# A change to a kernel

A Trainium2 kernel in raw Bass. Each change is traced through the code before it is run; then its result is given, and at the end why.

## The inputs

The reference program's inputs, by name, type and shape:

~~~text
x: float32 [1250, 512]
src: int32 [20000]
dst: int32 [20000]
L0_gnn_W: float32 [512, 512]
L0_gnn_a: float32 [1024, 1]
L0_gnn_base_w: float32 [512, 512]
L0_gnn_spline_w: float32 [512, 512, 8]
L1_gnn_W: float32 [3, 512, 512]
L1_gnn_b: float32 [3, 512]
L1_gnn_gamma: float32 [3, 512]
L1_gnn_beta: float32 [3, 512]
~~~

## The kernel

This version passes the check below. Parts that the changes do not touch are left out, as marked.

~~~python
from contextlib import ExitStack
import concourse.bass as bass
from concourse import mybir
F32 = mybir.dt.float32
F32R = mybir.dt.float32r
F16 = mybir.dt.float16
I32 = mybir.dt.int32
ALU = mybir.AluOpType
ACT = mybir.ActivationFunctionType
AX = mybir.AxisListType.X
P = 128
N = 1250
D = 512
E = 20000
LAYERS = 3
NT = -(-N // P)
NP = NT * P
DC = D // P
NG = 3
G = 418
NGP = NG * G
TAIL = N - (NT - 1) * P
LASTG = N - (NG - 1) * G
HALF = NP // 2
HB = HALF // 2
SUB = P // 2
STEPS = NP // SUB
WIN = 10
CHUNKS = 160
WINDOWS = CHUNKS // WIN
EP = CHUNKS * P
NO_NODE = 4096
ROWS = 125
ROWLEN = E // ROWS
SPL = 8
KB = SPL + 1
BLK = DC * D
INV_STEP = 2.5
LEAK = 0.2
EPS = 1e-5
PAIR = 2
UNITS = KB * DC // PAIR
SUNITS = SPL * DC // PAIR
RING = 6
EARLY = 2
AHEAD = 4
YB = 4
def build(nc, x, xT, src_c, dst_c, dst_flat, W, a, wk, gwT, gvec, outT):
    x1_dram = nc.dram_tensor("x1_scratch", (D, N), F32, kind="Internal").ap()
    with ExitStack() as ctx:
        def sem(name):
            return ctx.enter_context(nc.semaphore(name))
        base = 16512
        used = {}
        def at(name, col, shape, dt):
            size = 1
            for s in shape:
                size *= s
            size = size * (2 if dt == F16 else 4)
            used[name] = (col, col + -(-size // 4))
            return nc.alloc_sbuf_tensor_at(name, [P, *shape], dt, offset=base + 4 * col)
        Z1, Z2, Z3, Z4, Z5 = 0, 12800, 31232, 36352, 50432
        CT = at("CT", Z1, [NT, NP], F16)
        C16 = at("C16", Z1 + 6400, [NT, NP], F16)
        Wat = at("Wat", Z1, [DC, D], F32)
        abc = at("abc", Z1 + 2048, [2, D], F32)
        XT = at("XT", Z1, [DC, NGP], F32)
        CF = at("CF", Z1, [NT, NP], F32R)
        WKf = at("WKf", Z2, [KB, BLK], F32)
        WKh = at("WKh", Z2, [KB, 2, BLK], F16)
        XH = at("XH", Z2, [DC, NP], F32R)
        XL = at("XL", Z2 + 5120, [DC, NP], F32R)
        GWf = at("GWf", Z2 + 10240, [DC, D], F32)
        GWH = at("GWH", Z2 + 12288, [DC, D], F32R)
        GWL = at("GWL", Z2 + 14336, [DC, D], F32R)
        C9 = at("C9", Z2 + 16384, [NP], F16)
        XR = at("XR", Z2, [DC, NGP], F32)
        hx = at("hx", Z3, [NT, D], F32)
        EX = at("EX", Z3, [3, NP], F32)
        EX1 = at("EX1", Z3 + 3 * NP, [NP], F32)
        AGG = at("AGG", Z3, [DC, NGP], F32)
        Z = at("Z", Z3, [DC, NGP], F32)
        hH = at("hH", Z4, [NT, D], F16)
        hL = at("hL", Z4 + 2560, [NT, D], F16)
        OS = at("OS", Z4 + 5120, [2, WIN, HALF], F16)
        AL = at("AL", Z4 + 5120, [NT, NP], F16)
        U = at("U", Z4 + 5120, [NP], F32)
        SCR = at("SCR", Z4 + 6400, [NP], F32)
        MSK = at("MSK", Z4 + 7680, [2, NP], F16)
        DG = at("DG", Z4 + 8960, [2, NT, P], F32)
        DG2 = at("DG2", Z4 + 11520, [NT, P], F32)
        OD = at("OD", Z4 + 11520, [2, P, WIN], F16)
        WAB = at("WAB", Z4 + 12800, [2, D], F32)
        PQ = at("PQ", Z4 + 11520, [2, NP], F32)
        WS = at("WS", Z4 + 11520, [2, BLK // 2], F32)
        UC = PAIR * G
# ... lines 97 to 99 left out
        BHL = at("BHL", Z4 + 10 * UC, [RING, 2, PAIR, G], F16)
# ... lines 101 to 105 left out
        YH = at("YH", Z4, [NT, D], F32R)
        YL = at("YL", Z4 + 5120, [NT, D], F32R)
        z5 = [Z5]
        def small(name, shape, dt=F32):
            h = at(name, z5[0], shape, dt)
            z5[0] = -(-used[name][1] // 8) * 8
            return h
# ... lines 113 to 125 left out
        cen = small("cen", [SPL])
        tiny = small("tiny", [2])
        mv = small("mv", [3, NT])
        lnr = small("lnr", [2, NT])
        st = small("st", [2, NT])
        mx = small("mx", [6, NT])
        tmin = small("tmin", [2])
        wss = small("wss", [KB])
        wsc = small("wsc", [4])
        dvc = small("dvc", [NT])
        gpar = small("gpar", [3, LAYERS, DC])
# ... lines 137 to 152 left out
        JC = at("JC", Z4 + 5120, [STEPS, CHUNKS], F32)
        JW = at("JW", Z4 + 2560, [2 * DC, D], F16)
        JH = at("JH", Z4 + 5120, [2 * NT, D], F16)
        dsti2 = at("dsti2", Z4, [CHUNKS], I32)
        rowd = at("rowd", Z4 + 160, [ROWLEN], F32)
        DVD = at("DVD", Z4 + 5120, [NT, P], F32)
        tot = at("tot", Z4 + 320, [4, STEPS + 2], F32)
        RDN = at("RDN", Z4 + 13568, [G], F32)
        bank = ctx.enter_context(nc.psum_tensor("bank", [P, 8, 512], F32))
        WSR = [WS[:, 0, :], WS[:, 1, :], WS3[:, :]]
# ... lines 163 to 172 left out
        gw_in = sem("gw_in")
        gpar_in = sem("gpar_in")
        counts_done = sem("counts_done")
        totals_done = sem("totals_done")
        ctl_set = sem("ctl_set")
        iota_wide = sem("iota_wide")
        window_set = sem("window_set")
        g_window_set = sem("g_window_set")
        onehots = sem("onehots")
        g_onehots = sem("g_onehots")
        g_onehots_used = sem("g_onehots_used")
        sub_counted = sem("sub_counted")
        sub_copied = sem("sub_copied")
        tposed = sem("tposed")
        tposed_out = sem("tposed_out")
        squares = sem("squares")
        degs_done = sem("degs_done")
        degs_out = sem("degs_out")
        ln_rowstd = sem("ln_rowstd")
        dv_diag = sem("dv_diag")
        dvb_set = sem("dvb_set")
        dvc_set = sem("dvc_set")
        ln_inv = sem("ln_inv")
        ln_added = sem("ln_added")
        ln_sqadded = sem("ln_sqadded")
        dv_spread = sem("dv_spread")
        norm_set = sem("norm_set")
        ln_std = sem("ln_std")
        bn_var = sem("bn_var")
        bn_std = sem("bn_std")
        wa_diag = sem("wa_diag")
        wa_spread = sem("wa_spread")
        wa_set = sem("wa_set")
        ln_rows = sem("ln_rows")
        h_rows = sem("h_rows")
        h_high = sem("h_high")
        h_low = sem("h_low")
        t_diag = sem("t_diag")
        t_spread = sem("t_spread")
        t_used = sem("t_used")
        pq_diag = sem("pq_diag")
        pq_spread = sem("pq_spread")
        pq_set = sem("pq_set")
        exps = sem("exps")
        att_f32 = sem("att_f32")
        att_high = sem("att_high")
        att_low = sem("att_low")
        agg_unit = sem("agg_unit")
        agg_out = sem("agg_out")
        rden_set = sem("rden_set")
        xpad_set = sem("xpad_set")
        sumsq_set = sem("sumsq_set")
        sumsq_done = sem("sumsq_done")
        wscale_set = sem("wscale_set")
        wk_scaled = sem("wk_scaled")
        wk_high = sem("wk_high")
        wk_low = sem("wk_low")
        k_abs = sem("k_abs")
        k_clip = sem("k_clip")
        k_sq = sem("k_sq")
        k_cubea = sem("k_cubea")
        k_cubeb = sem("k_cubeb")
        k_val = sem("k_val")
        k_silu = sem("k_silu")
        k_high = sem("k_high")
        k_low = sem("k_low")
        k_used = sem("k_used")
        kan_copied = sem("kan_copied")
        x1_out = sem("x1_out")
        ln_sum = sem("ln_sum")
        ln_dev = sem("ln_dev")
        ln_sqr = sem("ln_sqr")
        ln_var = sem("ln_var")
        ln_y = sem("ln_y")
        x_high = sem("x_high")
        x_low = sem("x_low")
        c9_set = sem("c9_set")
        cf_copied = sem("cf_copied")
        cf_set = sem("cf_set")
        xpads_zero = sem("xpads_zero")
        gw_high = sem("gw_high")
        gw_low = sem("gw_low")
        y_done = sem("y_done")
        y_high = sem("y_high")
        y_low = sem("y_low")
        z_done = sem("z_done")
        z_out = sem("z_out")
        bn_set = sem("bn_set")
        relu_set = sem("relu_set")
        xr_in = sem("xr_in")
        out_set = sem("out_set")
        stored = sem("stored")
        def each(ap, n):
            return bass.AP(ap.tensor, ap.offset, [ap.ap[0], [0, n], ap.ap[1]])
        def wide(ap, m):
            return bass.AP(ap.tensor, ap.offset, [ap.ap[0], ap.ap[1], [0, m]])
        block = ctx.enter_context(nc.Block())
        @block.sync
        def _(sp):
            sp.dma_start(dsti[:, :], dst_c).then_inc(edges_in, 16)
            sp.dma_start(srci[:, :], src_c).then_inc(edges_in, 16)
            sp.dma_start(rowi[0:ROWS, :], bass.AP(dst_flat.tensor, 0, [[ROWLEN, ROWS], [1, ROWLEN + 1]])
                         ).then_inc(edges_in, 16)
            sp.dma_start(Wat[:, :, :], W.rearrange("(c p) o -> p c o", p=P)).then_inc(att_in, 16)
            sp.dma_start(abc[:, :, :].rearrange("p a b -> p (a b)"), bass.AP(a.tensor, 0, [[0, P], [1, 2 * D]])
                         ).then_inc(att_in, 16)
            sp.wait_ge(pads_set, 1)
            sp.dma_start(hx[:, 0:NT - 1, :], x[0:(NT - 1) * P, :].rearrange("(t p) d -> p t d", p=P)).then_inc(x_in, 16)
            sp.dma_start(hx[0:TAIL, NT - 1, :], x[(NT - 1) * P:N, :]).then_inc(x_in, 16)
            for i in range(KB):
                if i >= 1:
                    sp.wait_ge(wk_in, 16 * i)
                sp.dma_start(WKf[:, i, :].rearrange("p (c o) -> p c o", c=DC),
                             wk[i * D:(i + 1) * D, :].rearrange("(c p) o -> p c o", p=P)).then_inc(wk_in, 16)
            sp.dma_start(gpar[:, :, :, :], gvec).then_inc(gpar_in, 16)
            sp.wait_ge(agg_unit, (DC + 1) * NG)
            sp.dma_start(XT[:, :, 0:N], xT.rearrange("(c p) n -> p c n", p=P)).then_inc(xT_in, 16)
            sp.wait_ge(kan_copied, NG + 1)
            sp.dma_start(x1_dram.rearrange("(c p) n -> p c n", p=P), XT[:, :, 0:N]).then_inc(x1_out, 16)
            for l in range(LAYERS):
                if l > 0:
                    sp.wait_ge(gw_low, l)
                else:
                    sp.wait_ge(k_used, NG * UNITS + RING)
                sp.dma_start(GWf[:, :, :], gwT[l].rearrange("(c p) o -> p c o", p=P)).then_inc(gw_in, 16)
            sp.wait_ge(y_done, LAYERS * NT)
            sp.wait_ge(x1_out, 16)
            sp.dma_start(XR[:, :, 0:N], x1_dram.rearrange("(c p) n -> p c n", p=P)).then_inc(xr_in, 16)
            for c in range(DC):
                sp.wait_ge(out_set, c + 1)
                sp.dma_start(outT[c * P:(c + 1) * P, :], Z[:, c, 0:N]).then_inc(stored, 16)
            sp.wait_ge(stored, 16 * DC)
        @block.gpsimd
        def _(pool):
            nc.gpsimd.memset(hx[:, NT - 1, :], 0.0).then_inc(pads_set, 1)
            nc.gpsimd.iota(iota[:, :], pattern=[[1, HALF]], base=0, channel_multiplier=0,
                           allow_small_or_imprecise_dtypes=True).then_inc(consts_set, 1)
            nc.gpsimd.memset(ident[:, :], 0.0)
            pool.drain()
            nc.gpsimd.affine_select(out=ident[:, :], in_=ident[:, :], compare_op=ALU.not_equal, fill=1.0, base=0,
                                    pattern=[[-1, P]], channel_multiplier=1)
            pool.drain()
            nc.gpsimd.tensor_copy(ident16[:, :], ident[:, :]).then_inc(consts_set, 1)
            for t in range(NT):
                pool.wait_ge(h_high, t + 1)
                nc.gpsimd.tensor_tensor(hL[:, t, :], hx[:, t, :], hH[:, t, :], ALU.subtract).then_inc(h_low, 1)
            for j in range(NT):
                pool.wait_ge(att_high, j + 1)
                nc.gpsimd.tensor_tensor(AL[:, j, :], EX[:, j % 3, :], CT[:, j, :], ALU.subtract).then_inc(att_low, 1)
            for n in range(2 * KB):
                pool.wait_ge(wk_scaled, 2 * (n // 2) + 2)
                pool.wait_ge(wk_high, n + 1)
                part = slice(n % 2 * (BLK // 2), (n % 2 + 1) * (BLK // 2))
                nc.gpsimd.tensor_tensor(WKh[:, n // 2, 1, part], WSR[n % 3], WKh[:, n // 2, 0, part], ALU.subtract
                                        ).then_inc(wk_low, 1)
            pool.wait_ge(agg_unit, (DC + 1) * NG)
            nc.gpsimd.memset(XT[:, :, N:NGP], 0.0).then_inc(xpad_set, 1)
            with pool.Fori(0, NG) as g:
                for u in range(SUNITS):
                    pool.wait_ge(k_sq, g * SUNITS + (u + 1))
                    nc.gpsimd.tensor_tensor(kd[:, u % 2, :], kd[:, u % 2, :], kb[:, u % 2, :], ALU.mult
                                            ).then_inc(k_cubeb, 1)
            pool.wait_ge(k_used, NG * UNITS + RING)
            nc.gpsimd.memset(XH[:, :, NGP:NP].bitcast(F32), 0.0).then_inc(xpads_zero, 1)
            nc.gpsimd.memset(XL[:, :, NGP:NP].bitcast(F32), 0.0).then_inc(xpads_zero, 1)
            pool.wait_ge(dvc_set, 1)
            nc.gpsimd.tensor_tensor(DG[:, 0, :, :], each(ident[:, :], NT), wide(dvc[:, :], P), ALU.mult
                                    ).then_inc(dv_diag, 1)
            def split_weights(l):
                pool.wait_ge(gw_high, l + 1)
                nc.gpsimd.tensor_tensor(GWL[:, :, :], GWf[:, :, :], GWH[:, :, :].bitcast(F32), ALU.subtract
                                        ).then_inc(gw_low, 1)
# ... lines 345 to 353 left out
        def _(act):
            act.wait_ge(wa_spread, 1)
            nc.scalar.copy(WAB[:, :, :], bank[:, 4:6, :]).then_inc(wa_set, 1)
            def copy_sub(t, half, n):
                act.wait_ge(sub_counted, n + 2)
                for s in range(2):
                    src = bank[s * SUB:(s + 1) * SUB, 2 * half:2 * half + 2, 0:HB]
                    dst = CT[half * SUB:(half + 1) * SUB, t:t + 1, s * HALF:(s + 1) * HALF]
                    ins = nc.scalar.copy(dst.rearrange("p a (b c) -> p (a b) c", b=2), src)
                ins.then_inc(sub_copied, 1)
            def statistics(t):
                act.wait_ge(x_in, 32)
                act.wait_ge(wa_set, 1)
                for i in range(2):
                    nc.scalar.activation(bank[:, 4 + i, :], hx[:, t + i, :], ACT.Identity, accum_out=mv[:, 0, t + i:t + i + 1])
                act.drain()
                nc.scalar.mul(mv[:, 1, t:t + 2], mv[:, 0, t:t + 2], -1.0 / D)
                act.drain()
                for i in range(2):
                    nc.scalar.activation(bank[:, 4 + i, :], hx[:, t + i, :], ACT.Square, bias=mv[:, 1, t + i:t + i + 1],
                                         accum_out=mv[:, 2, t + i:t + i + 1])
                act.drain()
            def activations(t):
                act.wait_ge(ln_rows, 1)
                for i in (t, t + 1):
                    nc.scalar.activation(hx[:, i, :], hx[:, i, :], ACT.Relu, bias=lnr[:, 1, i:i + 1],
                                         scale=lnr[:, 0, i:i + 1]).then_inc(h_rows, 1)
                for i in (t, t + 1):
                    act.wait_ge(h_rows, i + 1)
                    nc.scalar.copy(hH[:, i, :], hx[:, i, :]).then_inc(h_high, 1)
            for t in range(NT):
                if t < NT // 2:
                    statistics(2 * t)
                else:
                    activations(2 * t - NT)
                for half in range(2):
                    copy_sub(t, half, 2 * t + (half + 1))
                if t == NT // 2 - 1:
                    nc.scalar.activation(lnr[:, 0, :], mv[:, 2, :], ACT.Sqrt, bias=tiny[:, 1:2], scale=1.0 / D
                                         ).then_inc(ln_rowstd, 1)
                if t < KB:
                    act.wait_ge(wk_in, 16 * (t + 1))
                    nc.scalar.activation(bank[:, 4:8, :].rearrange("p b c -> p (b c)"), WKf[:, t, :], ACT.Square,
                                         accum_out=wss[:, t:t + 1]).then_inc(squares, 1)
                    act.wait_ge(squares, t + 1)
            for t in range(NT):
                for b in range(2):
                    act.wait_ge(tposed, 2 * t + b + 1)
                    nc.scalar.copy(C16[:, 5 * b:5 * b + 5, t * P:(t + 1) * P],
                                   bank16[:, 2 * (t % 2) + b, 0:5 * P].rearrange("p (s c) -> p s c", s=5)
                                   ).then_inc(tposed_out, 1)
            act.wait_ge(degs_done, 1)
            nc.scalar.activation(dvc[:, :], bank[:, 0, 0:NT], ACT.Sqrt, bias=1.0).then_inc(degs_out, 1)
            act.wait_ge(sumsq_done, 1)
            nc.scalar.activation(wsc[:, 2:3], bank[:, 7, 0:1], ACT.Sqrt, bias=tiny[:, 0:1]).then_inc(norm_set, 1)
            act.wait_ge(pq_spread, 1)
            nc.scalar.copy(PQ[:, 0, :], bank[:, 0:3, :].rearrange("p b c -> p (b c)")[:, 0:NP])
            act.wait_ge(pq_spread, 2)
            nc.scalar.copy(PQ[:, 1, :], bank[:, 3:6, :].rearrange("p b c -> p (b c)")[:, 0:NP]).then_inc(pq_set, 1)
            act.wait_ge(pq_set, 1)
            act.wait_ge(h_low, NT)
            def exponentials(j):
                if j >= 3:
                    act.wait_ge(att_low, j - 2)
                if j >= 2:
                    act.wait_ge(att_f32, j - 1)
                nc.scalar.activation(EX[:, j % 3, :], PQ[:, 0, :], ACT.Exp, bias=mx[:, 4, j:j + 1])
                nc.scalar.activation(EX2[j % 2], PQ[:, 1, :], ACT.Exp, bias=mx[:, 5, j:j + 1]).then_inc(exps, 1)
            exponentials(0)
            for j in range(NT):
                if j + 1 < NT:
                    exponentials(j + 1)
                act.wait_ge(att_f32, j + 1)
                nc.scalar.copy(CT[:, j, :], EX[:, j % 3, :]).then_inc(att_high, 1)
            act.wait_ge(wscale_set, 1)
            act.wait_ge(att_f32, NT)
            for i in range(KB):
                for n in (2 * i, 2 * i + 1):
                    if n >= 3:
                        act.wait_ge(wk_low, n - 2)
                    part = slice(n % 2 * (BLK // 2), (n % 2 + 1) * (BLK // 2))
                    nc.scalar.mul(WSR[n % 3], WKf[:, i, part], wsc[:, 0:1]).then_inc(wk_scaled, 1)
                for n in (2 * i, 2 * i + 1):
                    act.wait_ge(wk_scaled, n + 1)
                    part = slice(n % 2 * (BLK // 2), (n % 2 + 1) * (BLK // 2))
                    nc.scalar.copy(WKh[:, i, 0, part], WSR[n % 3]).then_inc(wk_high, 1)
            act.wait_ge(agg_out, NG * DC)
            with act.Fori(0, NG) as g:
                def distance(u):
                    act.wait_ge(agg_out, NG * DC)
                    src = AGG[:, PAIR * (u % 2):PAIR * (u % 2) + PAIR, bass.ds(g * G, G)]
                    nc.scalar.activation(kv[:, u % 2, :].rearrange("p (c n) -> p c n", c=PAIR), src, ACT.Abs,
                                         bias=cen[:, u // 2:u // 2 + 1], scale=INV_STEP).then_inc(k_abs, 1)
                def high(u):
                    act.wait_ge(k_used, g * UNITS + (u + 1))
                    nc.scalar.copy(BHL[:, u % RING, 0, :, :], kc[u % 3].rearrange("p (c n) -> p c n", c=PAIR)
                                   ).then_inc(k_high, 1)
                distance(0)
                for u in range(SUNITS):
                    if u + 1 < SUNITS:
                        distance(u + 1)
                    if u >= 2:
                        act.wait_ge(k_val, g * SUNITS + (u - 1))
                        high(u - 2)
                    act.wait_ge(k_clip, g * SUNITS + (u + 1))
                    act.wait_ge(k_low, g * UNITS + (u + 1))
                    nc.scalar.activation(kc[u % 3], ka[:, u % 2, :], ACT.Square, scale=(1.0 / 6.0) ** 0.5)
                    nc.scalar.activation(kd[:, u % 2, :], kb[:, u % 2, :], ACT.Square, scale=(4.0 / 6.0) ** 0.5
                                         ).then_inc(k_sq, 1)
                for u in range(SUNITS, UNITS):
                    act.wait_ge(k_low, g * UNITS + (u + 1))
                    act.wait_ge(k_val, g * SUNITS + (u - 1))
                    high(u - 2)
                    src = AGG[:, PAIR * (u % 2):PAIR * (u % 2) + PAIR, bass.ds(g * G, G)]
                    nc.scalar.activation(kc[u % 3].rearrange("p (c n) -> p c n", c=PAIR), src, ACT.Silu
                                         ).then_inc(k_silu, 1)
                for u in range(SUNITS, UNITS):
                    act.wait_ge(k_silu, g * (UNITS - SUNITS) + (u - SUNITS + 1))
                    high(u)
            def deviation(g):
                act.wait_ge(ln_var, g + 1)
                if g >= 2:
                    act.wait_ge(ln_y, g - 1)
                nc.scalar.activation(rst[:, g % 2, :], bank[:, 6 + g % 2, 0:G], ACT.Sqrt, bias=tiny[:, 1:2],
                                     scale=1.0 / D).then_inc(ln_std, 1)
            def high_part(g):
                act.wait_ge(ln_y, g + 1)
                nc.scalar.activation(XH[:, :, g * G:(g + 1) * G], AGG[:, :, g * G:(g + 1) * G], ACT.Relu
                                     ).then_inc(x_high, 1)
            def squared(g):
                act.wait_ge(ln_dev, g + 1)
                if g >= 2:
                    act.wait_ge(ln_sqadded, g - 1)
                nc.scalar.activation(sq2[:, g % 2, :, :], AGG[:, :, g * G:(g + 1) * G], ACT.Square).then_inc(ln_sqr, 1)
            act.wait_ge(k_used, NG * UNITS + RING)
            nc.scalar.copy(C9[:, :], C16[:, NT - 1, :]).then_inc(c9_set, 1)
            squared(0)
            act.wait_ge(gw_in, 16)
            nc.scalar.copy(GWH[:, :, :], GWf[:, :, :]).then_inc(gw_high, 1)
            deviation(0)
            squared(1)
            act.wait_ge(dv_spread, 1)
            nc.scalar.copy(dvb[:, :], bank[:, 0:3, :].rearrange("p b c -> p (b c)")[:, 0:NP]).then_inc(dvb_set, 1)
            high_part(0)
            deviation(1)
            squared(2)
            high_part(1)
            deviation(2)
            def widen(t):
                act.wait_ge(c9_set, 1)
                act.wait_ge(x1_out, 16)
                act.wait_ge(ln_dev, NG)
                if t >= NT // 2:
                    act.wait_ge(cf_copied, t)
                src = C9[:, :] if t == NT - 1 else C16[:, t, :]
                nc.scalar.copy(CF[:, t, :], src).then_inc(cf_copied, 1)
            def feature_high(l, t):
                act.wait_ge(y_done, l * NT + (t + 1))
                nc.scalar.mul(YH[:, t, :], bank[:, t % YB, :], dvc[:, t:t + 1]).then_inc(y_high, 1)
            for t in range(EARLY):
                feature_high(0, t)
            high_part(NG - 1)
            for t in range(EARLY):
                widen(t)
            def layer(l, first, last):
                for t in range(EARLY if first else 0, NT):
                    if first:
                        widen(t)
                    feature_high(l, t)
                if not last:
                    act.wait_ge(gw_in, l * 16 + 32)
                    nc.scalar.copy(GWH[:, :, :], GWf[:, :, :]).then_inc(gw_high, 1)
                for c in range(DC):
                    act.wait_ge(bn_var, l * DC + (c + 1))
                    nc.scalar.activation(bnc[:, 2, c:c + 1], bnm[:, 1:2], ACT.Sqrt, bias=tiny[:, 1:2]).then_inc(bn_std, 1)
                    act.wait_ge(bn_set, l * DC + (c + 1))
                    nc.scalar.activation(Z[:, c, :], Z[:, c, :], ACT.Relu, bias=bnc[:, 1, c:c + 1],
                                         scale=bnc[:, 0, c:c + 1]).then_inc(relu_set, 1)
                    if not last:
                        act.wait_ge(relu_set, l * DC + (c + 1))
                        nc.scalar.copy(XH[:, c, 0:NGP], Z[:, c, :]).then_inc(x_high, 1)
# ... lines 535 to 539 left out
        def _(dve):
            V = nc.vector
            def diagonals(out, cols, done):
                n = out.shape[1]
                V.tensor_tensor(out, each(ident[:, :], n), wide(cols, P), ALU.mult).then_inc(done, 1)
            V.memset(ones[:, :], 1.0)
            V.memset(ones16[:, :], 1.0)
            V.memset(zero16[:, :], 0.0)
            V.memset(cnt[:, :], 0.0)
            for p in range(SPL):
                V.memset(cen[:, p:p + 1], 0.5 * SPL - 0.5 - p)
            V.memset(tiny[:, 0:1], 1e-30)
            V.memset(tiny[:, 1:2], EPS)
            dve.drain()
            V.memset(wsc[:, :], 0.0).then_inc(consts2_set, 1)
            for i, (free, n) in enumerate(((sub_counted, 2), (g_onehots_used, 2), (sub_copied, 2), (k_used, RING),
                                           (k_low, 3), (kan_copied, 1), (y_low, YB), (z_out, YB))):
                V.memset(junk[:, i:i + 1], 0.0).then_inc(free, n)
            dve.wait_ge(edges_in, 48)
# ... lines 559 to 562 left out
            dve.drain()
            V.tensor_scalar(tmp[:, :], srcm[:, :], float(HALF), None, ALU.is_ge)
            V.tensor_copy(key[:, :], dsti2[:, :])
            V.tensor_tensor(rowd[0:ROWS, :], rowf[0:ROWS, 1:ROWLEN + 1], rowf[0:ROWS, 0:ROWLEN], ALU.subtract)
            dve.drain()
            V.tensor_tensor(key[:, :], key[:, :], dstf[:, :], ALU.add)
            V.scalar_tensor_tensor(srcm[:, :], tmp[:, :], -float(HALF), srcm[:, :], ALU.mult, ALU.add)
            V.tensor_scalar(junk[0:ROWS, :], rowd[0:ROWS, :], 0.0, None, ALU.is_lt, ALU.add,
                            accum_out=cnt[0:ROWS, STEPS + 1:STEPS + 2])
            dve.drain()
            V.scalar_tensor_tensor(key[:, :], tmp[:, :], float(SUB), key[:, :], ALU.mult, ALU.add)
            for d in range(1, STEPS + 1):
                ins = V.tensor_scalar(JC[:, d - 1, :], dstf[:, :], float(SUB * d), None, ALU.is_lt, ALU.add,
                                      accum_out=cnt[:, d:d + 1])
            ins.then_inc(counts_done, 1)
            dve.wait_ge(att_in, 32)
            for k in range(2):
                for c in range(DC):
                    V.tensor_tensor_reduce(out=JW[:, k * DC + c, :], in0=Wat[:, c, :], in1=abc[:, k, :], scale=1.0, scalar=0.0,
                                           op0=ALU.mult, op1=ALU.add, accum_out=wacol[:, k * DC + c:k * DC + c + 1])
            dve.drain()
            dve.wait_ge(consts_set, 2)
# ... lines 585 to 588 left out
            dve.drain()
            V.tensor_scalar(ctl[0:1, 0:STEPS], ctl[0:1, 0:STEPS], 7, None, ALU.arith_shift_right)
            dve.drain()
            V.tensor_scalar(ctl[0:1, 0:STEPS], ctl[0:1, 0:STEPS], CHUNKS - WIN, None, ALU.min)
            dve.drain()
            V.tensor_copy(tot[0:1, 1, 0:STEPS], ctl[0:1, 0:STEPS])
            dve.drain()
            V.scalar_tensor_tensor(tot[0:1, 2, 0:STEPS], tot[0:1, 1, 0:STEPS], -float(P), tot[0:1, 0, 1:STEPS + 1],
                                   ALU.mult, ALU.add)
            dve.drain()
            V.tensor_scalar(tot[0:1, 2, 0:STEPS], tot[0:1, 2, 0:STEPS], float(WIN * P), 0.0, ALU.subtract, ALU.max)
            dve.drain()
            V.tensor_copy(tot[0:1, 2, STEPS:STEPS + 1], tot[0:1, 0, STEPS + 1:STEPS + 2])
# ... lines 602 to 606 left out
            dve.wait_ge(wa_spread, 1)
            V.tensor_scalar(koff[:, :], iota[:, 0:STEPS + 1], float(P), None, ALU.mult)
            V.tensor_copy(iotaw[:, :, :], wide(iota[:, 0:P], WIN)).then_inc(iota_wide, 1)
            dve.wait_ge(iota_wide, 1)
            def extract(first, step, buf, done):
                V.tensor_scalar(kwin[:, buf, :], key[:, bass.ds(first, WIN)], koff[:, bass.ds(step, 1)], None,
                                ALU.subtract)
                V.tensor_copy(swin[:, buf, :], srcm[:, bass.ds(first, WIN)]).then_inc(done, 1)
            def destination_rows(buf):
                V.tensor_tensor(OD[:, buf, :, :], iotaw[:, :, :], each(kwin[:, buf, :], P), ALU.is_equal)
            def source_rows(buf, k0, k1, ready):
                for k in range(k0, k1):
                    ins = V.tensor_scalar(OS[:, buf, k, :], iota[:, :], swin[:, buf, k:k + 1], None, ALU.is_equal)
                ins.then_inc(ready, 1)
            def row_scales():
                dve.wait_ge(ln_rowstd, 1)
                V.reciprocal(lnr[:, 0, :], lnr[:, 0, :])
                dve.drain()
                V.tensor_tensor(lnr[:, 1, :], mv[:, 1, :], lnr[:, 0, :], ALU.mult).then_inc(ln_rows, 1)
            bad = dve.value_load(ctl[0:1, STEPS:STEPS + 1], min_val=0, max_val=1 << 20)
            with dve.If(bad > 0):
                def every_window(d):
                    with dve.Fori(0, WINDOWS // 2) as w:
                        for buf in range(2):
                            n = (d * (WINDOWS // 2) + w) * 2 + buf
                            dve.wait_ge(g_onehots_used, n + 1)
                            extract(w * (2 * WIN) + buf * WIN, d, buf, g_window_set)
                            dve.wait_ge(g_window_set, n + 1)
                            destination_rows(buf)
                            source_rows(buf, 0, WIN // 2, g_onehots)
                            source_rows(buf, WIN // 2, WIN, g_onehots)
# ... lines 638 to 643 left out
            with dve.Else():
                extract(dve.value_load(ctl[0:1, 0:1], min_val=0, max_val=CHUNKS - WIN), 0, 0, window_set)
                def one_window(t):
                    for half in range(2):
                        dve.wait_ge(sub_counted, t * 2 + (half + 1))
                        dve.wait_ge(window_set, t * 2 + (half + 1))
                        destination_rows(half)
                        source_rows(half, 0, WIN // 2, onehots)
                        first = dve.value_load(ctl[0:1, bass.ds(t * 2 + (half + 1), 1)], min_val=0, max_val=CHUNKS - WIN)
                        dve.drain()
                        extract(first, t * 2 + (half + 1), 1 - half, window_set)
                        source_rows(half, WIN // 2, WIN, onehots)
                with dve.Fori(0, NT // 2) as t:
                    one_window(t)
                row_scales()
                with dve.Fori(NT // 2, NT) as t:
                    one_window(t)
                dve.nop()
            dve.wait_ge(wa_set, 1)
            dve.wait_ge(sub_counted, STEPS + 2)
            for k in (1, 0):
                for t in range(NT):
                    dve.wait_ge(h_rows, t + 1)
                    V.tensor_tensor_reduce(out=JH[:, 2 * t + k, :], in0=hx[:, t, :], in1=WAB[:, k, :], scale=1.0, scalar=0.0,
                                           op0=ALU.mult, op1=ALU.add, accum_out=st[:, k, t:t + 1])
                dve.drain()
                if k == 1:
                    diagonals(DG2[:, :, :], st[:, 1, :], t_diag)
            dve.wait_ge(squares, KB)
            V.tensor_reduce(wsc[:, 0:1], wss[:, :], AX, ALU.add).then_inc(sumsq_set, 1)
            V.tensor_copy(mx[:, 4, :], st[:, 1, :])
            V.tensor_scalar(mx[:, 5, :], st[:, 1, :], LEAK, None, ALU.mult)
            dve.wait_ge(t_spread, 1)
            trow = bank[:, 5:8, :].rearrange("p b c -> p (b c)")[:, 0:NP]
            V.tensor_reduce(tmin[:, 0:1], trow, AX, ALU.min)
            dve.drain()
            V.tensor_scalar(tmin[:, 1:2], tmin[:, 0:1], 1.0, None, ALU.subtract)
            dve.drain()
            V.tensor_scalar(U[:, :], trow, tmin[:, 1:2], None, ALU.subtract).then_inc(t_used, 1)
            dve.wait_ge(tposed_out, 2 * NT)
            V.tensor_scalar(MSK[:, 0, :], C16[:, 0, :], 1.0, None, ALU.min)
            for s in range(NT):
                dve.drain()
                if s + 1 < NT:
                    V.tensor_scalar(MSK[:, (s + 1) % 2, :], C16[:, s + 1, :], 1.0, None, ALU.min)
                V.tensor_tensor_reduce(out=SCR[:, :], in0=MSK[:, s % 2, :], in1=U[:, :], scale=1.0, scalar=0.0,
                                       op0=ALU.mult, op1=ALU.max, accum_out=mx[:, 0, s:s + 1])
            dve.drain()
            V.scalar_tensor_tensor(mx[:, 0, :], mx[:, 0, :], tmin[:, 1:2], st[:, 0, :], ALU.add, ALU.add)
            dve.drain()
            V.scalar_tensor_tensor(mx[:, 1, :], mx[:, 0, :], LEAK, mx[:, 0, :], ALU.mult, ALU.max)
            dve.drain()
            V.tensor_tensor(mx[:, 2, :], st[:, 0, :], mx[:, 1, :], ALU.subtract)
            V.scalar_tensor_tensor(mx[:, 3, :], st[:, 0, :], LEAK, mx[:, 1, :], ALU.mult, ALU.subtract)
            dve.drain()
            for k in range(2):
                diagonals(DG[:, k, :, :], mx[:, 2 + k, :], pq_diag)
            dve.wait_ge(norm_set, 1)
            V.reciprocal(wsc[:, 1:2], wsc[:, 2:3])
            dve.drain()
            V.tensor_scalar(wsc[:, 1:2], wsc[:, 1:2], 16384.0, None, ALU.mult)
            dve.drain()
            V.tensor_scalar(wsc[:, 0:1].bitcast(I32), wsc[:, 1:2].bitcast(I32), 0x7F800000, None, ALU.bitwise_and)
            dve.drain()
            V.reciprocal(wsc[:, 1:2], wsc[:, 0:1]).then_inc(wscale_set, 1)
            for j in range(NT):
                dve.wait_ge(exps, j + 1)
                V.tensor_tensor(EX[:, j % 3, :], EX[:, j % 3, :], EX2[j % 2], ALU.max)
                dve.drain()
                V.scalar_tensor_tensor(EX[:, j % 3, :], EX[:, j % 3, :], 1.0, CT[:, j, :], ALU.min, ALU.mult
                                       ).then_inc(att_f32, 1)
            for g in range(NG):
                u = (DC + 1) * g
                dve.wait_ge(agg_unit, u + 1)
                dve.drain()
                V.tensor_scalar(RDN[:, :], bank[:, u % 8, 0:G], 1e-30, None, ALU.max)
                dve.drain()
                V.reciprocal(RDN[:, :], RDN[:, :]).then_inc(rden_set, 1)
                dve.wait_ge(rden_set, g + 1)
                for c in range(DC):
                    dve.wait_ge(agg_unit, u + 2 + c)
                    V.tensor_tensor(AGG[:, c, g * G:(g + 1) * G], bank[:, (u + 1 + c) % 8, 0:G], RDN[:, :], ALU.mult
                                    ).then_inc(agg_out, 1)
            dve.wait_ge(agg_unit, (DC + 1) * NG)
            def low(g, u):
                dve.wait_ge(k_high, g * UNITS + (u + 1))
                V.tensor_tensor(BHL[:, u % RING, 1, :, :].rearrange("p c n -> p (c n)"), kc[u % 3],
                                BHL[:, u % RING, 0, :, :].rearrange("p c n -> p (c n)"), ALU.subtract).then_inc(k_low, 1)
            def turn(g, u):
                v = (u - 1) % 2
                if u < SUNITS:
                    dve.wait_ge(k_abs, g * SUNITS + (u + 1))
                    V.tensor_scalar(ka[:, u % 2, :], kv[:, u % 2, :], 2.0, 2.0, ALU.min, ALU.subtract)
                    V.tensor_scalar(kb[:, u % 2, :], kv[:, u % 2, :], 1.0, 1.0, ALU.min, ALU.subtract
                                    ).then_inc(k_clip, 1)
                if u >= 1:
                    dve.wait_ge(k_sq, g * SUNITS + u)
                    V.tensor_tensor(kc[(u - 1) % 3], kc[(u - 1) % 3], ka[:, v, :], ALU.mult).then_inc(k_cubea, 1)
                if u >= 2:
                    low(g, u - 2)
# ... lines 744 to 747 left out
            def group(g, last):
# ... lines 749 to 758 left out
                for c in range(DC):
                    xc = XT[:, c, bass.ds(g * G, G)]
                    ins = V.scalar_tensor_tensor(xc, bank[:, c, 0:G], wsc[:, 1:2], xc, ALU.mult, ALU.add)
                ins.then_inc(kan_copied, 1)
            V.reciprocal(dvc[:, :], dvc[:, :]).then_inc(dvc_set, 1)
            for u in range(AHEAD):
# ... lines 765 to 768 left out
            def chunk_sum(out, src, done):
                V.tensor_tensor(out, src[:, 0, :], src[:, 1, :], ALU.add)
                V.tensor_tensor(lnp[:, :], src[:, 2, :], src[:, 3, :], ALU.add)
                dve.drain()
                V.tensor_tensor(out, out, lnp[:, :], ALU.add).then_inc(done, 1)
                dve.drain()
            def added(g):
                if g >= 2:
                    dve.wait_ge(ln_sum, g - 1)
                chunk_sum(lnx[:, g % 2, :], XT[:, :, g * G:(g + 1) * G], ln_added)
            def centered(g):
                dve.wait_ge(ln_sum, g + 1)
                for c in range(DC):
                    ins = V.scalar_tensor_tensor(AGG[:, c, g * G:(g + 1) * G], bank[:, 4 + g % 2, 0:G], -1.0 / D,
                                                 XT[:, c, g * G:(g + 1) * G], ALU.mult, ALU.add)
                ins.then_inc(ln_dev, 1)
            def squares_added(g):
                dve.wait_ge(ln_sqr, g + 1)
                if g >= 1:
                    dve.wait_ge(ln_var, g)
                chunk_sum(lnq[:, 0, :], sq2[:, g % 2, :, :], ln_sqadded)
            def inverse(g):
                dve.wait_ge(ln_std, g + 1)
                V.reciprocal(rst[:, g % 2, :], rst[:, g % 2, :]).then_inc(ln_inv, 1)
            def normalized(g):
                dve.wait_ge(ln_inv, g + 1)
                for c in range(DC):
                    y = AGG[:, c, g * G:(g + 1) * G]
                    ins = V.tensor_tensor(y, y, rst[:, g % 2, :], ALU.mult)
                ins.then_inc(ln_y, 1)
            def split_low(g):
                dve.wait_ge(x_high, g + 1)
                y = slice(g * G, (g + 1) * G)
                V.scalar_tensor_tensor(XL[:, :, y], AGG[:, :, y], 0.0, XH[:, :, y].bitcast(F32), ALU.max, ALU.subtract
                                       ).then_inc(x_low, 1)
            def feature_low(l, t):
                dve.wait_ge(y_high, l * NT + (t + 1))
                V.scalar_tensor_tensor(YL[:, t, :], bank[:, t % YB, :], dvc[:, t:t + 1], YH[:, t, :].bitcast(F32),
                                       ALU.mult, ALU.subtract).then_inc(y_low, 1)
            added(0)
            added(1)
# ... lines 810 to 828 left out
            def finish(l, c, last):
                if last:
                    dve.wait_ge(xr_in, 16)
                    dve.wait_ge(relu_set, l * DC + (c + 1))
                    V.tensor_tensor(Z[:, c, 0:N], Z[:, c, 0:N], XR[:, c, 0:N], ALU.add).then_inc(out_set, 1)
                else:
                    dve.wait_ge(x_high, l * DC + (NG + c + 1))
                    V.tensor_tensor(XL[:, c, 0:NGP], Z[:, c, :], XH[:, c, 0:NGP].bitcast(F32), ALU.subtract
                                    ).then_inc(x_low, 1)
            def layer(l, first, last):
                for t in range(EARLY if first else 0, NT):
                    feature_low(l, t)
                for c in range(DC):
                    for g in range(NG):
                        u = c * NG + g
                        dve.wait_ge(z_done, l * (DC * NG) + (u + 1))
                        V.tensor_tensor(Z[:, c, g * G:(g + 1) * G], bank[:, YB + u % YB, 0:G],
                                        dvb[:, g * G:(g + 1) * G], ALU.mult).then_inc(z_out, 1)
                        dve.drain()
                        V.bn_stats(bnz[:, g, :], Z[:, c, g * G:min((g + 1) * G, N)])
                    dve.drain()
                    V.bn_aggr(bnm[:, :], bnz[:, :, :]).then_inc(bn_var, 1)
# ... lines 851 to 856 left out
                    dve.drain()
                    V.tensor_tensor(bnc[:, 0, c:c + 1], bnc[:, 2, c:c + 1], gamma, ALU.mult)
                    V.tensor_tensor(bnc[:, 3, c:c + 1], b, bnc[:, 3, c:c + 1], ALU.subtract)
                    dve.drain()
                    V.scalar_tensor_tensor(bnc[:, 1, c:c + 1], bnc[:, 3, c:c + 1], bnc[:, 0, c:c + 1], beta,
                                           ALU.mult, ALU.add).then_inc(bn_set, 1)
                finish(l, DC - 1, last)
            layer(0, True, False)
# ... lines 865 to 868 left out
        def _(pe):
# ... lines 870 to 872 left out
            mm(bank[0:1, 0, 0:STEPS + 2], ones[:, 0:1], cnt[:, :], start=True, stop=True).then_inc(totals_done, 1)
            def spread(b0, dg, n, done=None):
                for i in range(n):
                    ins = mm(bank[:, b0 + i // 4, (i % 4) * P:(i % 4 + 1) * P], ones[:, :], dg[:, i, :],
                             start=True, stop=True)
                if done is not None:
                    ins.then_inc(done, 1)
            pe.wait_ge(wa_diag, 1)
            spread(4, DG[:, 0, :, :], 2 * DC, wa_spread)
            pe.wait_ge(ctl_set, 1)
            def count(half, buf, n, ready, used, start, stop):
                for k in range(WIN):
                    if k % (WIN // 2) == 0:
                        pe.wait_ge(ready, n * 2 + (k // (WIN // 2) + 1))
                    for b in range(2):
                        ins = mm(bank[:, 2 * half + b, 0:HB], OD[:, buf, :, k], OS[:, buf, k, b * HB:(b + 1) * HB],
                                 start=(start and k == 0), stop=(stop and k == WIN - 1))
                return ins.then_inc(used, 1)
# ... lines 891 to 912 left out
            for t in range(NT):
                for b in range(2):
                    if t >= 2:
                        pe.wait_ge(tposed_out, 2 * t + b - 3)
                    for s in range(5):
                        ins = nc.tensor.transpose(bank16[:, 2 * (t % 2) + b, s * P:(s + 1) * P],
                                                  CT[:, t, (5 * b + s) * P:(5 * b + s + 1) * P], ident16[:, :])
                    ins.then_inc(tposed, 1)
                if t == NT // 2:
                    pe.wait_ge(t_diag, 1)
                    pe.wait_ge(squares, KB)
                    spread(5, DG2, NT, t_spread)
            pe.wait_ge(tposed_out, 2 * NT)
            for t in range(NT):
                for s in range(NT):
                    ins = mm(bank[:, 0, t:t + 1], C16[:, s, t * P:(t + 1) * P], ones16[:, 0:1], start=(s == 0),
                             stop=(s == NT - 1))
            ins.then_inc(degs_done, 1)
            pe.wait_ge(sumsq_set, 1)
            pe.wait_ge(t_used, 1)
            mm(bank[:, 7, 0:1], ones[:, :], wsc[:, 0:1], start=True, stop=True).then_inc(sumsq_done, 1)
            pe.wait_ge(pq_diag, 1)
            pe.wait_ge(degs_out, 1)
# ... lines 936 to 938 left out
            def attend(g, k, j):
                cols = slice(g * G, (g + 1) * G)
                if k == 0:
                    parts = [(ones16[:, :], CT), (ones16[:, :], AL)]
                else:
                    fh, fl = (h[:, j, (k - 1) * P:k * P] for h in (hH, hL))
                    parts = [(fh, CT), (fh, AL), (fl, CT)]
                for i, (lhs, m) in enumerate(parts):
                    ins = mm(bank[:, ((DC + 1) * g + k) % 8, 0:G], lhs, m[:, j, cols],
                             start=(j == 0 and i == 0), stop=(j == NT - 1 and i == len(parts) - 1))
                if j == NT - 1:
                    ins.then_inc(agg_unit, 1)
# ... lines 951 to 966 left out
            with pe.Fori(0, NG) as g:
                for u in range(UNITS):
                    pe.wait_ge(k_low, g * UNITS + (u + 4))
                    if u == 0:
                        pe.wait_ge(kan_copied, g + 1)
                    for o in range(DC):
                        for q in range(PAIR):
# ... lines 974 to 980 left out
            def means(g):
                pe.wait_ge(ln_added, g + 1)
                if g >= 2:
                    pe.wait_ge(ln_dev, g - 1)
                mm(bank[:, 4 + g % 2, 0:G], ones[:, :], lnx[:, g % 2, :], start=True, stop=True).then_inc(ln_sum, 1)
            def variances(g):
                pe.wait_ge(ln_sqadded, g + 1)
                if g >= 2:
                    pe.wait_ge(ln_std, g - 1)
                mm(bank[:, 6 + g % 2, 0:G], ones[:, :], lnq[:, 0, :], start=True, stop=True).then_inc(ln_var, 1)
# ... lines 991 to 999 left out
            def feature(t, c):
                xh, xl = (X[:, c, t * P:(t + 1) * P] for X in (XH, XL))
                for i, (lhs, rhs) in enumerate(((xh, GWH), (xh, GWL), (xl, GWH))):
                    ins = mm(bank[:, t % YB, :], lhs, rhs[:, c, :], start=(c == 0 and i == 0),
                             stop=(c == DC - 1 and i == 2))
                if c == DC - 1:
                    ins.then_inc(y_done, 1)
            def layer(l, first):
# ... lines 1008 to 1014 left out
                for t in range(0 if first else YB, NT):
                    pe.wait_ge(y_low, l * NT + (t + 1))
                    if first:
                        pe.wait_ge(x_low, min(NG, -(-(t + 1) * P // G)))
                    for c in range(DC):
                        feature(t, c)
# ... lines 1021 to 1038 left out
_ORDER = ["x", "xT", "src_c", "dst_c", "dst_flat", "W", "a", "wk", "gwT", "gvec"]
def kernel(**inputs):
# ... lines 1041 to 1061 left out
    aps = [nc.dram_tensor(f"in_{k}", arrays[k].shape, mybir.dt.from_np(arrays[k].dtype), kind="ExternalInput").ap()
           for k in _ORDER]
    out = nc.dram_tensor("outT", (D, N), F32, kind="ExternalOutput").ap()
# ... lines 1065 to 1068 left out
~~~

## The check

Each version is built for the chip and then run in the instruction-level simulator with its race detector on. The run must end, and the outputs must be finite and agree with the reference within bounds. A version can fail by a data race, a semaphore race, a deadlock, NaN or inf, wrong values, a read of memory that it has not written, or a refusal by the build. The simulator fills memory that was never written with NaN and refuses most reads of bytes that still belong to an earlier tile.

## Change 1, to the kernel above

~~~diff
--- before.py
+++ after.py
@@ -210,6 +210,8 @@
         t_diag = sem("t_diag")
         t_spread = sem("t_spread")
         t_used = sem("t_used")
+        mask_set = sem("mask_set")
+        mask_used = sem("mask_used")
         pq_diag = sem("pq_diag")
         pq_spread = sem("pq_spread")
         pq_set = sem("pq_set")
@@ -287,14 +289,15 @@
             sp.dma_start(gpar[:, :, :, :], gvec).then_inc(gpar_in, 16)
             sp.wait_ge(agg_unit, (DC + 1) * NG)
             sp.dma_start(XT[:, :, 0:N], xT.rearrange("(c p) n -> p c n", p=P)).then_inc(xT_in, 16)
-            sp.wait_ge(kan_copied, NG + 1)
-            sp.dma_start(x1_dram.rearrange("(c p) n -> p c n", p=P), XT[:, :, 0:N]).then_inc(x1_out, 16)
             for l in range(LAYERS):
                 if l > 0:
                     sp.wait_ge(gw_low, l)
                 else:
                     sp.wait_ge(k_used, NG * UNITS + RING)
                 sp.dma_start(GWf[:, :, :], gwT[l].rearrange("(c p) o -> p c o", p=P)).then_inc(gw_in, 16)
+                if l == 0:
+                    sp.wait_ge(kan_copied, NG + 1)
+                    sp.dma_start(x1_dram.rearrange("(c p) n -> p c n", p=P), XT[:, :, 0:N]).then_inc(x1_out, 16)
             sp.wait_ge(y_done, LAYERS * NT)
             sp.wait_ge(x1_out, 16)
             sp.dma_start(XR[:, :, 0:N], x1_dram.rearrange("(c p) n -> p c n", p=P)).then_inc(xr_in, 16)
@@ -402,6 +405,11 @@
                     nc.scalar.copy(C16[:, 5 * b:5 * b + 5, t * P:(t + 1) * P],
                                    bank16[:, 2 * (t % 2) + b, 0:5 * P].rearrange("p (s c) -> p s c", s=5)
                                    ).then_inc(tposed_out, 1)
+            for s in range(NT):
+                if s >= 2:
+                    act.wait_ge(mask_used, s - 1)
+                act.wait_ge(t_spread, 1)
+                nc.scalar.activation(MSK[:, s % 2, :], C16[:, s, :], ACT.Sign).then_inc(mask_set, 1)
             act.wait_ge(degs_done, 1)
             nc.scalar.activation(dvc[:, :], bank[:, 0, 0:NT], ACT.Sqrt, bias=1.0).then_inc(degs_out, 1)
             act.wait_ge(sumsq_done, 1)
@@ -485,13 +493,14 @@
                 if g >= 2:
                     act.wait_ge(ln_sqadded, g - 1)
                 nc.scalar.activation(sq2[:, g % 2, :, :], AGG[:, :, g * G:(g + 1) * G], ACT.Square).then_inc(ln_sqr, 1)
+            nc.scalar.activation(wsc[:, 3:4], tiny[:, 0:1], ACT.Sqrt)
             act.wait_ge(k_used, NG * UNITS + RING)
             nc.scalar.copy(C9[:, :], C16[:, NT - 1, :]).then_inc(c9_set, 1)
             squared(0)
             act.wait_ge(gw_in, 16)
             nc.scalar.copy(GWH[:, :, :], GWf[:, :, :]).then_inc(gw_high, 1)
+            squared(1)
             deviation(0)
-            squared(1)
             act.wait_ge(dv_spread, 1)
             nc.scalar.copy(dvb[:, :], bank[:, 0:3, :].rearrange("p b c -> p (b c)")[:, 0:NP]).then_inc(dvb_set, 1)
             high_part(0)
@@ -681,13 +690,11 @@
             dve.drain()
             V.tensor_scalar(U[:, :], trow, tmin[:, 1:2], None, ALU.subtract).then_inc(t_used, 1)
             dve.wait_ge(tposed_out, 2 * NT)
-            V.tensor_scalar(MSK[:, 0, :], C16[:, 0, :], 1.0, None, ALU.min)
             for s in range(NT):
+                dve.wait_ge(mask_set, s + 1)
                 dve.drain()
-                if s + 1 < NT:
-                    V.tensor_scalar(MSK[:, (s + 1) % 2, :], C16[:, s + 1, :], 1.0, None, ALU.min)
                 V.tensor_tensor_reduce(out=SCR[:, :], in0=MSK[:, s % 2, :], in1=U[:, :], scale=1.0, scalar=0.0,
-                                       op0=ALU.mult, op1=ALU.max, accum_out=mx[:, 0, s:s + 1])
+                                       op0=ALU.mult, op1=ALU.max, accum_out=mx[:, 0, s:s + 1]).then_inc(mask_used, 1)
             dve.drain()
             V.scalar_tensor_tensor(mx[:, 0, :], mx[:, 0, :], tmin[:, 1:2], st[:, 0, :], ALU.add, ALU.add)
             dve.drain()
~~~

### Trace

1. The hunks, in order.
- Two new semaphores, `mask_set` and `mask_used`.
- SP: the `x1_dram` store and its wait `kan_copied >= NG + 1` move behind the load of `gwT[0]` into `GWf`. Touches `XT`, `GWf`, `x1_out`, `gw_in`, `k_used`.
- ACT: a new loop of ten `Sign` activations, `C16[:, s, :]` into `MSK[:, s % 2, :]`. It waits on `mask_used` and `t_spread` and increments `mask_set`.
- ACT: a new `Sqrt` from `tiny[:, 0:1]` into `wsc[:, 3:4]`, with no semaphore.
- ACT: `squared(1)` moves ahead of `deviation(0)`. Touches `AGG`, `sq2`, `ln_dev`, `ln_sqr`, `ln_var`.
- DVE: the two `min` ops into `MSK` go. The reduce waits `mask_set >= s + 1` and increments `mask_used`.

2. Who writes `C16`, which the new `Sign` reads? The loop just above it on ACT:
`nc.scalar.copy(C16[:, 5 * b:5 * b + 5, t * P:(t + 1) * P], ...).then_inc(tposed_out, 1)`.
With NT = 10, that is 20 copies, and `tposed_out` ends at 20. Copy (t, b) writes rows 5b..5b+4, columns 128t..128t+127.
- `C16[:, 0, :]` spans all 1280 columns. It is written by the ten b = 0 copies, the last being (t = 9, b = 0), increment 19.
- Row 5 is completed by (9, 1), increment 20, the instruction directly in front of the new loop.

3. What orders those writes before the first `Sign`? At s = 0 the `mask_used` wait is skipped, and the only wait is `act.wait_ge(t_spread, 1)`.
- PE raises `t_spread` in `spread(5, DG2, NT, t_spread)` at t == 5, after that trip's transposes.
- At t = 5 PE has waited `tposed_out >= 2*5 + b - 3`, that is 7 and then 8.
- So `t_spread >= 1` implies that copies 1..8 (t = 0..3) are complete. It implies nothing about copies 9..20, which write columns 512..1279.

There is no `act.drain()` and no wait on `tposed_out` between the copy loop and the `Sign` loop. The removed readers on DVE sat behind `dve.wait_ge(tposed_out, 2 * NT)`. That wait remains on DVE, but the read has moved to ACT, in front of any such wait.

4. Does program order on ACT cover it? The Trainium skill, page "VectorE: DVE Perf Modes", reports stale reads measured for a same-engine read-after-write without a semaphore. It includes a ScalarE case and says the vendor compiler treats such a read as needing a semaphore. The Trainium skill, page "ScalarE: Activation LUTs", says back-to-back activations overlap. The queue's FIFO order therefore fixes issue, not the visibility of writes. The kernel guards its other ACT-to-ACT reads explicitly: `act.wait_ge(h_rows, i + 1)`, `act.wait_ge(pq_set, 1)`, `act.wait_ge(wk_scaled, n + 1)`. The read of `C16[:, 0, 512:1280]` at s = 0 has no ordering against copies (4, 0) through (9, 0). This is an unordered write and read of SBUF, present on every schedule.

5. Do later trips inherit an order? At s = 1 the situation is the same as at s = 0: row 1, same copies, only `t_spread`. At s = 2 the wait is `mask_used >= 1`. That comes from a DVE reduce which follows `dve.wait_ge(tposed_out, 20)`, so rows 2..9 are covered through DVE. The gap is confined to s = 0 and s = 1.

6. The `MSK` handshake.
- s = 2 writes slot 0 after `mask_used >= 1`, the completion of reduce 0, which read slot 0.
- s = 5 writes slot 1 after `mask_used >= 4`, reduce 3, slot 1.
- s = 9 writes slot 1 after 8, reduce 7, slot 1.
- DVE reduce s waits `mask_set >= s + 1`.

Each semaphore has one incrementing engine and ends at 10. Reduce 9 has no ACT waiter, but the `dve.drain()` after the loop precedes the read of `mx[:, 0, :]`. Slot reuse is sound.

7. Who held the bytes of `MSK` before? `MSK` covers columns Z4+7680..8960.
- `OS` covers 2·10·640·2/4 = 6400 columns, Z4+5120..11520.
- `JH` covers 20·512·2/4 = 5120 columns, Z4+5120..10240.

Both overlap `MSK`. `JH` rows `2*t + k` are written for k = 1 first, then `diagonals(DG2, ..., t_diag)` runs, then k = 0. `t_spread` follows `t_diag`, so it covers the k = 1 writes only. A `JH` row is 256 columns, so `MSK` overlaps rows 10..14: (7680−5120)/256 = 10 and (8960−5120)/256 = 15. Rows 10, 12 and 14 are k = 0 writes for t = 5, 6 and 7, issued on DVE after `t_diag`. Nothing orders them before ACT's `Sign`.
- Slot 0 (7680..8320) overlaps rows 10 and half of 12.
- Slot 1 (8320..8960) overlaps the rest of 12 and row 14.

This is a second unordered pair, a DVE write against an ACT write. In the passing version both writers were on DVE with `dve.drain()` between them. `OS` is released earlier, by `dve.wait_ge(sub_counted, STEPS + 2)` ahead of `t_diag`.

8. Can the new loop block? ACT needs `mask_used`. DVE reaches its loop after `squares`, `t_spread` and `tposed_out >= 20`, and ACT's share of these comes before the `Sign` loop. `sumsq_set` and `t_used` are raised before DVE's loop. `degs_out` and `norm_set` come later on ACT, and DVE needs them only after its loop. No cycle forms here.

9. Values and operands. `C16` holds edge counts, integers ≥ 0, so `Sign` gives 0 or 1, equal to `min(count, 1)`. Both operands are F16 in SBUF with 1280 elements each, which ScalarE can address.

10. The dummy `Sqrt`. `tiny` and `wsc` are set by DVE memsets ending in `consts2_set`, long before this point. No printed line reads `wsc[:, 3:4]`. Its neighbours are `high(u)` writing `BHL` and the copy into `C9`, both on disjoint bytes.

11. The SP reorder. The `GWf` load still waits `k_used >= 3·18 + 6 = 60`, which frees `WKh` in Z2. The store still waits `kan_copied >= 4`. DVE's `group` raises that from banks 0..3 and does not depend on `gw_in` in the printed lines. `widen` still waits `x1_out >= 16` before overwriting `XT` with `CF`. The store now precedes the l = 1 wait on `gw_low`, so `widen` is not held behind it.

12. `squared(1)` ahead of `deviation(0)`. It waits `ln_dev >= 2`, from `centered(1)`. The order of those DVE calls is in the left-out lines 810 to 828, so a cycle through `inverse(0)` and `ln_std` can be neither shown nor excluded. It writes `sq2` slot 1, apart from slot 0 that `squares_added(0)` reads. It would be met long after step 4 in any case.

13. Weighing. The first fault is expected in the new `Sign` loop at s = 0. It reads `C16` columns 512..1279 with no wait on the copies that wrote them (step 4). It also writes `MSK` over `JH` rows that DVE writes after `t_diag` (step 7). Both pairs lack an ordering on any schedule. The possible hang of step 12 rests on unseen lines and comes later. The forecast is a data race.

Verdict before the run: it fails with a data race (chance of passing: 7 in 100).

### Result

The version failed with a data race.

~~~text
RaceCondition: Single-core race (core 0)
READ(C16_50) without proper synchronization with prior op WRITE(C16_50) which is Activation instruction #113, but this READ is only synchronized with Activation instructions through #112.
Prior Instruction I-616 : ACT TensorCopy wait:S[tposed]>=17 out=[dt.float16@C16_50_set+1024:[[12800, 128], [1280, 5], [1, 128]]] in=[dt.float16@bank_set:[[8192, 128], [1, 640]]]  update:S[tposed_out]++1
Current Instruction I-624 : ACT Activation wait:S[t_spread]>=1 out=[dt.float16@MSK_75_set:[[2560, 128], [1, 1280]]] in=[dt.float16@C16_50_set:[[12800, 128], [1, 1280]], 0, 1, 0] func=ActivationFunctionType.Sign  update:S[mask_set]++1
~~~

## Trying a fix

Steps 4 and 7. I-616 waits `tposed >= 17`, copy (8, 0) at `C16+1024`, Activation #113. The read, I-624, is `Sign` s = 0, ordered only through #112. Needed: `tposed_out >= 20` for step 4, and `sumsq_set`, following the drained `JH` writes, for step 7.

~~~diff
--- before.py
+++ after.py
@@ -410,4 +410,6 @@
                     act.wait_ge(mask_used, s - 1)
                 act.wait_ge(t_spread, 1)
+                act.wait_ge(tposed_out, 2 * NT)
+                act.wait_ge(sumsq_set, 1)
                 nc.scalar.activation(MSK[:, s % 2, :], C16[:, s, :], ACT.Sign).then_inc(mask_set, 1)
             act.wait_ge(degs_done, 1)
~~~

All 20 copies now precede the first `Sign`, and both `JH` passes precede its write of `MSK`. DVE raises `sumsq_set` before its first `mask_set` wait and needs from ACT only `h_rows` and `squares`, raised earlier, so no cycle is added. The early `squared(1)` remains the main risk: if the unseen DVE order puts `inverse(0)` before `centered(1)`, ACT and DVE block each other. A hidden race is less likely. Chance of passing: 77 in 100.

The patched version passed the check.

The run confirms that the patch ends the reported race and the kernel does not hang; the patched version was not run on a chip. It cures the fault. `sumsq_set` closes step 7's pair, which no run tested alone, and gives up overlap of the first `Sign` with the k = 0 pass. The forecast's "needs from ACT only `h_rows` and `squares`" is false: DVE also waits on `wa_set` and `ln_rowstd`, both raised earlier.

## Why change 1 failed

The deciding rule comes from the message: a read on the same engine needs the writer's completion, not queue order. In the original kernel the readers were on DVE behind `dve.wait_ge(tposed_out, 2 * NT)`.

ACT's last copy waits `tposed >= 20`, which PE raises after `pe.wait_ge(tposed_out, 2 * t + b - 3)` = 16. Copies 1..16 are therefore ordered. Copies 17 and 19 write columns 1024..1279 of row 0 and are not.

The Trainium skill, page "VectorE: DVE Perf Modes", reports stale same-engine reads measured between consecutive ops. Here at least one copy, (9, 1), stands between the unordered writes of row 0 and the `Sign`, so harm on a chip from this pair is unsettled.

The trace in hindsight. Steps 3 and 4 decided it. Step 4 is false in "no ordering against copies (4, 0) through (9, 0)": ACT's own wait `tposed >= 20` follows PE's wait `tposed_out >= 16`, so only (8, 0) and (9, 0) are unordered. Step 13 repeats this as "columns 512..1279"; the true range is 1024..1279.

The second fault of step 7, `MSK` over `JH` rows 10, 12 and 14, is absent from the patched version, where `sumsq_set` follows those writes. Step 12 rested on left-out lines; the patched version keeps `squared(1)` ahead of `deviation(0)` and ends, which settles that doubt. Step 11 rested partly on the left-out part of `group`.

To carry over. When a read moves onto the engine that wrote the buffer, check that a wait, direct or by way of another engine, or an explicit drain still orders it after the writers' completion. When a write moves to another engine, check that it is still ordered after the last reads and writes of those bytes under every alias.
